# First version of the fused DLRM tower kernel: embedding look-up by one-hot matmul and indirect gather, pairwise dot products, and a three-layer MLP

A Trainium2 kernel in raw Bass, reviewed for correctness before it was run.

## The reference

~~~python
import numpy as np
import jax
import jax.numpy as jnp
def _softmax(x, axis=-1):
    return jax.nn.softmax(x, axis=axis)
def _gelu(x):
    return jax.nn.gelu(x, approximate=True)
def _silu(x):
    return jax.nn.silu(x)
def _sigmoid(x):
    return jax.nn.sigmoid(x)
def _layernorm(x, axis=-1, eps=1e-05):
    m = jnp.mean(x, axis=axis, keepdims=True)
    v = jnp.var(x, axis=axis, keepdims=True)
    return (x - m) / jnp.sqrt(v + eps)
def _scatter_add(tgt, idx, src, axis=0):
    return tgt.at[idx].add(src)
def _segment_sum(src, seg, n):
    return jax.ops.segment_sum(src, seg, n)
kernel_name = 'mk_dlrm_tower_d1_rec_r8_57714a'
def setup_inputs(seed: int=0):
    np.random.seed(seed)
    _w = jnp.asarray
    def _rec_inputs():
        import jax
        import jax.numpy as jnp
        _tk = jax.random.key(seed)
        ids = jnp.stack([jax.random.randint(jax.random.fold_in(_tk, 200 + f), (2048,), 0, v, jnp.int32) for f, v in enumerate([1000, 1250, 1250, 1250, 1000, 1250, 12500, 125000, 1000, 12500, 1000, 1250, 1000, 1250, 1250, 1250, 1000, 1000, 12500, 12500, 1250, 1000, 1000, 12500, 1000, 12500])], axis=1)
        tbl_0 = 0.05 * jax.random.normal(jax.random.fold_in(_tk, 500 + 0), (1000, 128), jnp.float32)
        tbl_1 = 0.05 * jax.random.normal(jax.random.fold_in(_tk, 500 + 1), (1250, 128), jnp.float32)
        tbl_2 = 0.05 * jax.random.normal(jax.random.fold_in(_tk, 500 + 2), (1250, 128), jnp.float32)
        tbl_3 = 0.05 * jax.random.normal(jax.random.fold_in(_tk, 500 + 3), (1250, 128), jnp.float32)
        tbl_4 = 0.05 * jax.random.normal(jax.random.fold_in(_tk, 500 + 4), (1000, 128), jnp.float32)
        tbl_5 = 0.05 * jax.random.normal(jax.random.fold_in(_tk, 500 + 5), (1250, 128), jnp.float32)
        tbl_6 = 0.05 * jax.random.normal(jax.random.fold_in(_tk, 500 + 6), (12500, 128), jnp.float32)
        tbl_7 = 0.05 * jax.random.normal(jax.random.fold_in(_tk, 500 + 7), (125000, 128), jnp.float32)
        tbl_8 = 0.05 * jax.random.normal(jax.random.fold_in(_tk, 500 + 8), (1000, 128), jnp.float32)
        tbl_9 = 0.05 * jax.random.normal(jax.random.fold_in(_tk, 500 + 9), (12500, 128), jnp.float32)
        tbl_10 = 0.05 * jax.random.normal(jax.random.fold_in(_tk, 500 + 10), (1000, 128), jnp.float32)
        tbl_11 = 0.05 * jax.random.normal(jax.random.fold_in(_tk, 500 + 11), (1250, 128), jnp.float32)
        tbl_12 = 0.05 * jax.random.normal(jax.random.fold_in(_tk, 500 + 12), (1000, 128), jnp.float32)
        tbl_13 = 0.05 * jax.random.normal(jax.random.fold_in(_tk, 500 + 13), (1250, 128), jnp.float32)
        tbl_14 = 0.05 * jax.random.normal(jax.random.fold_in(_tk, 500 + 14), (1250, 128), jnp.float32)
        tbl_15 = 0.05 * jax.random.normal(jax.random.fold_in(_tk, 500 + 15), (1250, 128), jnp.float32)
        tbl_16 = 0.05 * jax.random.normal(jax.random.fold_in(_tk, 500 + 16), (1000, 128), jnp.float32)
        tbl_17 = 0.05 * jax.random.normal(jax.random.fold_in(_tk, 500 + 17), (1000, 128), jnp.float32)
        tbl_18 = 0.05 * jax.random.normal(jax.random.fold_in(_tk, 500 + 18), (12500, 128), jnp.float32)
        tbl_19 = 0.05 * jax.random.normal(jax.random.fold_in(_tk, 500 + 19), (12500, 128), jnp.float32)
        tbl_20 = 0.05 * jax.random.normal(jax.random.fold_in(_tk, 500 + 20), (1250, 128), jnp.float32)
        tbl_21 = 0.05 * jax.random.normal(jax.random.fold_in(_tk, 500 + 21), (1000, 128), jnp.float32)
        tbl_22 = 0.05 * jax.random.normal(jax.random.fold_in(_tk, 500 + 22), (1000, 128), jnp.float32)
        tbl_23 = 0.05 * jax.random.normal(jax.random.fold_in(_tk, 500 + 23), (12500, 128), jnp.float32)
        tbl_24 = 0.05 * jax.random.normal(jax.random.fold_in(_tk, 500 + 24), (1000, 128), jnp.float32)
        tbl_25 = 0.05 * jax.random.normal(jax.random.fold_in(_tk, 500 + 25), (12500, 128), jnp.float32)
        _rk = jax.random.fold_in(_tk, 7)
        r_dense_features = -0.000520686 + 1.00062 * jax.random.normal(jax.random.fold_in(_rk, 101), (2048, 128), jnp.float32)
        W_top1 = 0.0405887 * jax.random.normal(jax.random.fold_in(_tk, 801), (607, 512), jnp.float32)
        W_top2 = 0.0441942 * jax.random.normal(jax.random.fold_in(_tk, 802), (512, 256), jnp.float32)
        W_top3 = 0.0625 * jax.random.normal(jax.random.fold_in(_tk, 803), (256, 1), jnp.float32)
        b_top1 = jnp.zeros((512,), jnp.float32)
        b_top2 = jnp.zeros((256,), jnp.float32)
        return (r_dense_features, ids, tbl_0, tbl_1, tbl_2, tbl_3, tbl_4, tbl_5, tbl_6, tbl_7, tbl_8, tbl_9, tbl_10, tbl_11, tbl_12, tbl_13, tbl_14, tbl_15, tbl_16, tbl_17, tbl_18, tbl_19, tbl_20, tbl_21, tbl_22, tbl_23, tbl_24, tbl_25, W_top1, b_top1, W_top2, b_top2, W_top3)
    r_dense_features, ids, tbl_0, tbl_1, tbl_2, tbl_3, tbl_4, tbl_5, tbl_6, tbl_7, tbl_8, tbl_9, tbl_10, tbl_11, tbl_12, tbl_13, tbl_14, tbl_15, tbl_16, tbl_17, tbl_18, tbl_19, tbl_20, tbl_21, tbl_22, tbl_23, tbl_24, tbl_25, W_top1, b_top1, W_top2, b_top2, W_top3 = _rec_inputs()
    def _L0_rec_setup():
        import jax, jax.numpy as jnp
        import numpy as np
        B, F, D = (2048, 26, 128)
        key = jax.random.key(seed)
        k1, k2 = jax.random.split(key)
        dense_features = jax.random.normal(k1, (B, D), dtype=jnp.float32)
        sparse_values = jax.random.normal(k2, (B, F, D), dtype=jnp.float32)
        return {'dense_features': dense_features, 'sparse_values': sparse_values}
    _L0_rec_all = _L0_rec_setup()
    _L0_rec_in = {k: v for k, v in _L0_rec_all.items() if k in ()}
    del _L0_rec_all
    return {'r_dense_features': r_dense_features, 'ids': ids, 'tbl_0': tbl_0, 'tbl_1': tbl_1, 'tbl_2': tbl_2, 'tbl_3': tbl_3, 'tbl_4': tbl_4, 'tbl_5': tbl_5, 'tbl_6': tbl_6, 'tbl_7': tbl_7, 'tbl_8': tbl_8, 'tbl_9': tbl_9, 'tbl_10': tbl_10, 'tbl_11': tbl_11, 'tbl_12': tbl_12, 'tbl_13': tbl_13, 'tbl_14': tbl_14, 'tbl_15': tbl_15, 'tbl_16': tbl_16, 'tbl_17': tbl_17, 'tbl_18': tbl_18, 'tbl_19': tbl_19, 'tbl_20': tbl_20, 'tbl_21': tbl_21, 'tbl_22': tbl_22, 'tbl_23': tbl_23, 'tbl_24': tbl_24, 'tbl_25': tbl_25, 'W_top1': W_top1, 'b_top1': b_top1, 'W_top2': W_top2, 'b_top2': b_top2, 'W_top3': W_top3}
def reference(r_dense_features, ids, tbl_0, tbl_1, tbl_2, tbl_3, tbl_4, tbl_5, tbl_6, tbl_7, tbl_8, tbl_9, tbl_10, tbl_11, tbl_12, tbl_13, tbl_14, tbl_15, tbl_16, tbl_17, tbl_18, tbl_19, tbl_20, tbl_21, tbl_22, tbl_23, tbl_24, tbl_25, W_top1, b_top1, W_top2, b_top2, W_top3):
    import jax
    import jax.numpy as jnp
    def _L0_rec_ref(dense_features, sparse_values):
        import jax, jax.numpy as jnp
        import numpy as np
        B, F, D = (2048, 26, 128)
        sd = jnp.einsum('bfd,bd->bf', sparse_values, dense_features)
        ss = jnp.einsum('bfd,bgd->bfg', sparse_values, sparse_values)
        iu, ju = jnp.triu_indices(F, k=1)
        pairs = ss[:, iu, ju]
        return jnp.concatenate([dense_features, sd, pairs], axis=1)
    e = jnp.stack([tbl_0[ids[:, 0]], tbl_1[ids[:, 1]], tbl_2[ids[:, 2]], tbl_3[ids[:, 3]], tbl_4[ids[:, 4]], tbl_5[ids[:, 5]], tbl_6[ids[:, 6]], tbl_7[ids[:, 7]], tbl_8[ids[:, 8]], tbl_9[ids[:, 9]], tbl_10[ids[:, 10]], tbl_11[ids[:, 11]], tbl_12[ids[:, 12]], tbl_13[ids[:, 13]], tbl_14[ids[:, 14]], tbl_15[ids[:, 15]], tbl_16[ids[:, 16]], tbl_17[ids[:, 17]], tbl_18[ids[:, 18]], tbl_19[ids[:, 19]], tbl_20[ids[:, 20]], tbl_21[ids[:, 21]], tbl_22[ids[:, 22]], tbl_23[ids[:, 23]], tbl_24[ids[:, 24]], tbl_25[ids[:, 25]]], axis=1)
    z = _L0_rec_ref(r_dense_features, e)
    z = z.reshape(z.shape[0], -1)
    h = jnp.concatenate([z, r_dense_features], axis=1)
    h = jnp.maximum(h @ W_top1 + b_top1, 0.0)
    h = jnp.maximum(h @ W_top2 + b_top2, 0.0)
    y = h @ W_top3
    return y
_drawn_inputs = setup_inputs
def setup_inputs(seed=0):
    import zlib
    import numpy as np
    out = dict(_drawn_inputs(seed))
    spreads = {'b_top1': (0.0, 0.1), 'b_top2': (0.0, 0.1)}
    factors = {}
    for name, (base, spread) in spreads.items():
        noise = np.random.default_rng([zlib.crc32(name.encode()), seed]).standard_normal(out[name].shape)
        drawn = base * np.exp(spread * noise) if base else spread * noise
        out[name] = jnp.asarray(drawn.astype(out[name].dtype))
    for name, factor in factors.items():
        out[name] = (out[name] * factor).astype(out[name].dtype)
    return out
~~~

## The kernel

A first version; none has passed the check yet.

The kernel computes the whole recommendation tower in eight tiles of 256 samples. Six 1000-row tables stay in SBUF as three bf16 parts and are read by one-hot matmuls, while the other twenty fields are gathered by indirect DMA and transposed on the tensor engine. Four samples share one Gram matmul. The upper-triangle pairs are moved by DMA into the layout of the first MLP layer, whose two dense-feature weight blocks are summed once up front. The MLP runs one tile behind, so that all engines overlap under hand-written semaphores.

~~~python
from contextlib import ExitStack
import numpy as np
import concourse.bass as bass
from concourse import mybir
P = 128
BATCH = 2048
D = 128
FIELDS = 26
FEATURES = FIELDS + 1
TILE = 256
TILES = BATCH // TILE
SUBS = TILE // P
H1, H2 = 512, 256
ONE_HOT = [0, 4, 8, 10, 12, 16]
GATHERED = [f for f in range(FIELDS) if f not in ONE_HOT]
OH = len(ONE_HOT)
OH_ROWS = 1000
CHUNKS = 8
OH_P = OH_ROWS // CHUNKS
PARTS = 3
GATHERS = len(GATHERED)
WEIGHT_LOADS = 8
GROUP = 4
GROUPS = len(GATHERED) // GROUP
assert GROUPS * GROUP == len(GATHERED)
TURNS = SUBS * GROUPS
FPAD = 32
QUAD = 4
COLS = FEATURES - 1
QUADS = TILE // QUAD
PER = 8
GRAMS = QUADS // PER
ORDER = [0] + [1 + f for f in ONE_HOT] + [1 + f for f in GATHERED]
PAIRS = FEATURES * COLS // 2
PAIR_CHUNKS = -(-PAIRS // P)
def pair_start(i):
    return i * COLS - i * (i - 1) // 2
def weight_rows():
    rows = []
    for i in range(FEATURES):
        for j in range(i + 1, FEATURES):
            a, b = sorted((ORDER[i], ORDER[j]))
            rows.append(D + pair_start(a) + b - a - 1)
    return rows + list(range(D)) + list(range(D + PAIRS, 2 * D + PAIRS))
def row_moves():
    moves = []
    for i in range(COLS):
        j, n = i + 1, COLS - i
        while n:
            at = pair_start(i) + j - i - 1
            k = min(n, P - at % P)
            moves.append((i, j, k, at // P, at % P))
            j, n = j + k, n - k
    return moves
MOVES = row_moves()
F32 = mybir.dt.float32
BF16 = mybir.dt.bfloat16
F16 = mybir.dt.float16
I32 = mybir.dt.int32
ALU = mybir.AluOpType
ACT = mybir.ActivationFunctionType
L1_BLOCKS = H1 // P
L2_BLOCKS = H2 // P
MLP_USES = L1_BLOCKS + L2_BLOCKS + 1
def build(nc, x_t, ids_gather, ids_one_hot, tables, w1, b1, w2, b2, w3, out):
    with ExitStack() as ctx:
        def sb(name, shape, dt=F32):
            return ctx.enter_context(nc.sbuf_tensor(name, shape, dt))
        def psum(name, shape):
            return ctx.enter_context(nc.psum_tensor(name, shape, F32))
        def sem(name):
            return ctx.enter_context(nc.semaphore(name))
        ident = sb("ident", [P, P])
        select = sb("select", [P, OH, P], F16)
        row_i = sb("row_i", [P, CHUNKS], I32)
        row_f = sb("row_f", [P, CHUNKS])
        table_parts = sb("table_parts", [P, PARTS, OH, CHUNKS, D], BF16)
        idx = [sb(f"idx{b}", [P, SUBS, GATHERS], I32) for b in range(2)]
        oh_ids = sb("oh_ids", [OH, BATCH], I32)
        oh_ids_h = sb("oh_ids_h", [P, BATCH], F16)
        one_hot = sb("one_hot", [P, 2, CHUNKS, TILE], BF16)
        x_sb = sb("x_sb", [P, BATCH])
        rows = sb("rows", [P, 2, SUBS, GATHERS, D])
        ET = sb("ET", [P, QUADS, QUAD, FPAD])
        gram = sb("gram", [P, COLS, TILE])
        z = [sb(f"z{b}", [P, PAIR_CHUNKS, TILE]) for b in range(2)]
        w1_sb = sb("w1_sb", [P, PAIR_CHUNKS + 1, H1])
        w1_again = sb("w1_again", [P, H1])
        w2_sb = sb("w2_sb", [P, L1_BLOCKS, H2])
        w3_sb = sb("w3_sb", [P, L2_BLOCKS])
        b1_sb = sb("b1_sb", [P, L1_BLOCKS])
        b2_sb = sb("b2_sb", [P, L2_BLOCKS])
        h1 = sb("h1", [P, L1_BLOCKS, TILE])
        h2 = sb("h2", [P, L2_BLOCKS, TILE])
        y = [sb(f"y{b}", [1, TILE]) for b in range(2)]
        table_f32 = gram[:, :, :].rearrange("p j b -> p (j b)")[:, 0:OH * CHUNKS * D]
        table_f32 = table_f32.rearrange("p (t c d) -> p t c d", t=OH, c=CHUNKS)
        ps_turn = psum("ps_turn", [P, 2, GROUP, P])
        ps_gram = psum("ps_gram", [P, 2, PER, P])
        ps_ids = psum("ps_ids", [P, 2, TILE])
        ps_acc = psum("ps_acc", [P, 2, TILE])
        idx_in = [sem(f"idx_in{b}") for b in range(2)]
        oh_ids_in = sem("oh_ids_in")
        x_in = sem("x_in")
        rows_in = [[[sem(f"rows_in{b}_{s}_{g}") for g in range(GROUPS)] for s in range(SUBS)] for b in range(2)]
        w_in = sem("w_in")
        table_in = [sem(f"table_in{t}") for t in range(OH)]
        zeroed = sem("zeroed")
        consts = sem("consts")
        row_f_done = sem("row_f_done")
        ids_zero = sem("ids_zero")
        ids_cast = sem("ids_cast")
        part_hi = sem("part_hi")
        rest_1 = sem("rest_1")
        part_mid = sem("part_mid")
        part_lo = sem("part_lo")
        w1_summed = sem("w1_summed")
        ids_spread = sem("ids_spread")
        one_hot_done = sem("one_hot_done")
        look_done = sem("look_done")
        look_out = sem("look_out")
        turned = [sem(f"turned{b}") for b in range(2)]
        turn_out = sem("turn_out")
        x_out = sem("x_out")
        gram_done = sem("gram_done")
        gram_out_dve = sem("gram_out_dve")
        gram_out_act = sem("gram_out_act")
        z_in = sem("z_in")
        acc_done = sem("acc_done")
        acc_out = sem("acc_out")
        z_read = [sem(f"z_read{b}") for b in range(2)]
        y_out = [sem(f"y_out{b}") for b in range(2)]
        def gram_block(g, s):
            at = s * QUADS + g * PER
            return (gram[0:COLS, :, at:at + PER],
                    ps_gram[s * FPAD:s * FPAD + COLS, g % 2, :, s * COLS:(s + 1) * COLS].rearrange("i q j -> i j q"))
        block = ctx.enter_context(nc.Block())
        @block.sync
        def _(sp):
            def load_idx(first, b):
                sp.dma_start(idx[b][:, :, :], ids_gather[bass.ds(first, TILE), :].rearrange(
                    "(s p) f -> p s f", p=P)).then_inc(idx_in[b], 16)
            def next_idx(i, u, b):
                first = sp.snap((i + 2) * TILE)
                sp.wait_ge(turned[b], TURNS * (u + 1))
                load_idx(first, b)
            def move_pairs(i, u, b):
                copies = sp.snap(2 * GRAMS * (i + 1))
                sp.wait_ge(z_read[b], u)
                sp.wait_ge(gram_out_act, copies)
                sp.wait_ge(gram_out_dve, copies)
                for row, j, k, c, p in MOVES:
                    sp.dma_start(z[b][p:p + k, c, :], gram[row:row + 1, j - 1:j - 1 + k, :]).then_inc(z_in, 16)
            load_idx(0, 0)
            load_idx(TILE, 1)
            sp.dma_start(oh_ids[:, :], ids_one_hot).then_inc(oh_ids_in, 16)
            for t in range(OH):
                sp.dma_start(table_f32[0:OH_P, t, :, :], tables[ONE_HOT[t]].rearrange(
                    "(p c) d -> p c d", c=CHUNKS)).then_inc(table_in[t], 16)
            sp.dma_start(x_sb[:, :], x_t).then_inc(x_in, 16)
            for c in range(PAIR_CHUNKS):
                k = min(P, PAIRS - c * P)
                sp.dma_start(w1_sb[0:k, c, :], w1[c * P:c * P + k, :]).then_inc(w_in, 16)
            sp.dma_start(w1_sb[:, PAIR_CHUNKS, :], w1[PAIRS:PAIRS + D, :]).then_inc(w_in, 16)
            sp.dma_start(w1_again[:, :], w1[PAIRS + D:PAIRS + 2 * D, :]).then_inc(w_in, 16)
            sp.dma_start(w2_sb[:, :, :], w2.rearrange("(c p) n -> p c n", p=P)).then_inc(w_in, 16)
            sp.dma_start(w3_sb[:, :], w3).then_inc(w_in, 16)
            sp.dma_start(b1_sb[:, :], b1).then_inc(w_in, 16)
            sp.dma_start(b2_sb[:, :], b2).then_inc(w_in, 16)
            with sp.Fori(0, TILES // 2 - 1) as u:
                for b in range(2):
                    next_idx(2 * u + b, u, b)
                    move_pairs(2 * u + b, u, b)
            for b in range(2):
                move_pairs(TILES - 2 + b, TILES // 2 - 1, b)
        @block.gpsimd
        def _(pool):
            pool.memset(ident[:, :], 0.0).then_inc(zeroed, 1)
            pool.memset(select[:, :, :], 0.0).then_inc(zeroed, 1)
            pool.memset(ET[:, :, :, FEATURES:FPAD], 0.0).then_inc(consts, 1)
            pool.iota(row_i[:, :], pattern=[[1, CHUNKS]], base=0, channel_multiplier=CHUNKS).then_inc(consts, 1)
            pool.wait_ge(zeroed, 2)
            pool.affine_select(out=ident[:, :], in_=ident[:, :], compare_op=ALU.not_equal, fill=1.0, base=0,
                               pattern=[[-1, P]], channel_multiplier=1).then_inc(consts, 1)
            pool.affine_select(out=select[:, :, :], in_=select[:, :, :], compare_op=ALU.not_equal, fill=1.0,
                               base=0, pattern=[[-1, OH], [0, P]], channel_multiplier=1).then_inc(consts, 1)
            with pool.Fori(0, TILES // 2) as u:
                for b in range(2):
                    pool.wait_ge(idx_in[b], 16 * (u + 1))
                    pool.wait_ge(consts, 4)
                    pool.wait_ge(turned[b], TURNS * u)
                    for s in range(SUBS):
                        for n, f in enumerate(GATHERED):
                            pool.indirect_dma_start(
                                out=rows[:, b, s, n, :], out_offset=None, in_=tables[f],
                                in_offset=bass.IndirectOffsetOnAxis(ap=idx[b][:, s, n:n + 1], axis=0),
                            ).then_inc(rows_in[b][s][n // GROUP], 16)
        @block.vector
        def _(dve):
            dve.memset(oh_ids_h[:, :], 0.0).then_inc(ids_zero, 1)
            dve.wait_ge(consts, 4)
            dve.tensor_copy(row_f[:, :], row_i[:, :]).then_inc(row_f_done, 1)
            dve.wait_ge(oh_ids_in, 16)
            dve.wait_ge(ids_zero, 1)
            dve.tensor_copy(oh_ids_h[0:OH, :], oh_ids[:, :]).then_inc(ids_cast, 1)
            for t in range(OH):
                dve.wait_ge(part_hi, t + 1)
                dve.tensor_tensor(table_f32[0:OH_P, t, :, :], table_f32[0:OH_P, t, :, :],
                                  table_parts[0:OH_P, 0, t, :, :], ALU.subtract).then_inc(rest_1, 1)
                dve.wait_ge(part_mid, t + 1)
                dve.tensor_tensor(table_parts[0:OH_P, 2, t, :, :], table_f32[0:OH_P, t, :, :],
                                  table_parts[0:OH_P, 1, t, :, :], ALU.subtract).then_inc(part_lo, 1)
            dve.wait_ge(w_in, 16 * WEIGHT_LOADS)
            dve.tensor_tensor(w1_sb[:, PAIR_CHUNKS, :], w1_sb[:, PAIR_CHUNKS, :], w1_again[:, :],
                              ALU.add).then_inc(w1_summed, 1)
            dve.wait_ge(row_f_done, 1)
            def one_hots(i):
                for t in range(OH):
                    dve.wait_ge(ids_spread, OH * i + t + 1)
                    dve.wait_ge(look_done, OH * i + (t - 1 if t >= 2 else 0))
                    dve.tensor_tensor(
                        one_hot[0:OH_P, t % 2, :, :],
                        ps_ids[0:OH_P, t % 2, :].unsqueeze(1).to_broadcast([OH_P, CHUNKS, TILE]),
                        row_f[0:OH_P, :].unsqueeze(2).to_broadcast([OH_P, CHUNKS, TILE]),
                        ALU.is_equal).then_inc(one_hot_done, 1)
            def gram_out(i):
                dve.wait_ge(z_in, 16 * len(MOVES) * i)
                for g in range(GRAMS):
                    dve.wait_ge(gram_done, GRAMS * i + g + 1)
                    for s in (0, 1):
                        dve.tensor_copy(*gram_block(g, s)).then_inc(gram_out_dve, 1)
            with dve.Fori(0, TILES) as i:
                one_hots(i)
                gram_out(i)
        @block.scalar
        def _(act):
            for t in range(OH):
                act.wait_ge(table_in[t], 16)
                act.activation(table_parts[0:OH_P, 0, t, :, :], table_f32[0:OH_P, t, :, :], ACT.Copy).then_inc(part_hi, 1)
                act.wait_ge(rest_1, t + 1)
                act.activation(table_parts[0:OH_P, 1, t, :, :], table_f32[0:OH_P, t, :, :], ACT.Copy).then_inc(part_mid, 1)
            act.wait_ge(x_in, 16)
            act.wait_ge(w_in, 16 * WEIGHT_LOADS)
            act.wait_ge(part_lo, OH)
            def features(i):
                act.wait_ge(gram_done, GRAMS * i)
                act.activation(ET[:, :, :, 0].rearrange("d q s -> d s q"), x_sb[:, bass.ds(i * TILE, TILE)].rearrange(
                    "d (s q) -> d s q", s=QUAD), ACT.Copy).then_inc(x_out, 1)
                for t in range(OH):
                    act.wait_ge(look_done, OH * i + t + 1)
                    act.activation(ET[:, :, :, 1 + t].rearrange("d q s -> d s q"),
                                   ps_acc[:, t % 2, :].rearrange("d (s q) -> d s q", s=QUAD), ACT.Copy).then_inc(look_out, 1)
            def turn_out_(i, u, b):
                for s in range(SUBS):
                    for g in range(GROUPS):
                        n = s * GROUPS + g
                        act.wait_ge(turned[b], TURNS * u + n + 1)
                        f = 1 + OH + g * GROUP
                        part = slice(s * QUAD // SUBS, (s + 1) * QUAD // SUBS)
                        act.activation(ET[:, :, part, f:f + GROUP].rearrange("d q s f -> d f s q"),
                                       ps_turn[:, n % 2, :, :].rearrange("d f (s q) -> d f s q", q=QUADS), ACT.Copy).then_inc(turn_out, 1)
            def gram_out(i):
                act.wait_ge(z_in, 16 * len(MOVES) * i)
                for g in range(GRAMS):
                    act.wait_ge(gram_done, GRAMS * i + g + 1)
                    for s in (2, 3):
                        act.activation(*gram_block(g, s), ACT.Copy).then_inc(gram_out_act, 1)
            def mlp_out(i, u, b):
                for m in range(L1_BLOCKS):
                    act.wait_ge(acc_done, MLP_USES * i + m + 1)
                    act.activation(h1[:, m, :], ps_acc[:, m % 2, :], ACT.Relu,
                                   bias=b1_sb[:, m:m + 1]).then_inc(acc_out, 1)
                for m in range(L2_BLOCKS):
                    act.wait_ge(acc_done, MLP_USES * i + L1_BLOCKS + m + 1)
                    act.activation(h2[:, m, :], ps_acc[:, (L1_BLOCKS + m) % 2, :], ACT.Relu,
                                   bias=b2_sb[:, m:m + 1]).then_inc(acc_out, 1)
                act.wait_ge(acc_done, MLP_USES * (i + 1))
                act.wait_ge(y_out[b], 16 * u)
                act.activation(y[b][:, :], ps_acc[0:1, (MLP_USES - 1) % 2, :], ACT.Copy).then_inc(acc_out, 1)
                act.wait_ge(acc_out, MLP_USES * (i + 1))
                act.dma_start(out[bass.ds(i * TILE, TILE), :].rearrange("b o -> o b"), y[b][:, :]).then_inc(y_out[b], 16)
            def tile(i, u, b, lag=True):
                features(i)
                turn_out_(i, u, b)
                gram_out(i)
                if lag:
                    mlp_out(i - 1, u - 1 + b, 1 - b)
            tile(0, 0, 0, lag=False)
            with act.Fori(0, TILES // 2 - 1) as k:
                tile(2 * k + 1, k, 1)
                tile(2 * k + 2, k + 1, 0)
            tile(TILES - 1, TILES // 2 - 1, 1)
            mlp_out(TILES - 1, TILES // 2 - 1, 1)
            for b in range(2):
                act.wait_ge(y_out[b], 16 * TILES // 2)
        @block.tensor
        def _(pe):
            def spread_ids(i, t):
                pe.wait_ge(one_hot_done, OH * i + (t - 1 if t >= 2 else 0))
                pe.matmul(ps_ids[0:OH_P, t % 2, :], select[:, t, 0:OH_P], oh_ids_h[:, bass.ds(i * TILE, TILE)],
                          start=True, stop=True).then_inc(ids_spread, 1)
            def look_up(i, first):
                spread_ids(i, 0)
                spread_ids(i, 1)
                for t in range(OH):
                    pe.wait_ge(one_hot_done, OH * i + t + 1)
                    if t >= 2:
                        pe.wait_ge(look_out, OH * i + t - 1)
                    elif not first:
                        pe.wait_ge(acc_out, MLP_USES * (i - 1))
                    for c in range(CHUNKS):
                        for part in range(PARTS):
                            last = pe.matmul(ps_acc[:, t % 2, :], table_parts[0:OH_P, part, t, c, :],
                                             one_hot[0:OH_P, t % 2, c, :], start=(c == 0 and part == 0),
                                             stop=(c == CHUNKS - 1 and part == PARTS - 1))
                    last.then_inc(look_done, 1)
                    if t + 2 < OH:
                        spread_ids(i, t + 2)
            def turn(i, u, b):
                for s in range(SUBS):
                    for g in range(GROUPS):
                        n = s * GROUPS + g
                        pe.wait_ge(turn_out, TURNS * i + (n - 1 if n >= 2 else 0))
                        pe.wait_ge(rows_in[b][s][g], 16 * GROUP * (u + 1))
                        for k in range(GROUP):
                            last = pe.transpose(ps_turn[:, n % 2, k, :], rows[:, b, s, g * GROUP + k, :], ident[:, :])
                        last.then_inc(turned[b], 1)
            def grams(i):
                pe.wait_ge(x_out, i + 1)
                pe.wait_ge(look_out, OH * (i + 1))
                pe.wait_ge(turn_out, TURNS * (i + 1))
                for g in range(GRAMS):
                    pe.wait_ge(gram_out_dve, 2 * (GRAMS * i + (g - 1 if g >= 2 else 0)))
                    pe.wait_ge(gram_out_act, 2 * (GRAMS * i + (g - 1 if g >= 2 else 0)))
                    for q in range(PER):
                        quad = ET[:, g * PER + q, :, :]
                        last = pe.matmul(ps_gram[:, g % 2, q, 0:QUAD * COLS], quad, quad[:, :, 1:FEATURES],
                                         start=True, stop=True)
                    last.then_inc(gram_done, 1)
            def mlp(i, b, after_look):
                for m in range(L1_BLOCKS):
                    if m >= 2:
                        pe.wait_ge(acc_out, MLP_USES * i + m - 1)
                    elif after_look:
                        pe.wait_ge(look_out, OH * (i + 2))
                    else:
                        pe.wait_ge(acc_out, MLP_USES * i)
                    w = slice(m * P, (m + 1) * P)
                    pe.matmul(ps_acc[:, m % 2, :], w1_sb[:, PAIR_CHUNKS, w], x_sb[:, bass.ds(i * TILE, TILE)],
                              start=True, stop=False)
                    if m == 0:
                        pe.wait_ge(z_in, 16 * len(MOVES) * (i + 1))
                    for c in range(PAIR_CHUNKS):
                        k = min(P, PAIRS - c * P)
                        last = pe.matmul(ps_acc[:, m % 2, :], w1_sb[0:k, c, w], z[b][0:k, c, :],
                                         start=False, stop=(c == PAIR_CHUNKS - 1))
                    last.then_inc(acc_done, 1)
                for m in range(L2_BLOCKS):
                    n = L1_BLOCKS + m
                    pe.wait_ge(acc_out, MLP_USES * i + (L1_BLOCKS if m == 0 else n - 1))
                    for c in range(L1_BLOCKS):
                        last = pe.matmul(ps_acc[:, n % 2, :], w2_sb[:, c, m * P:(m + 1) * P], h1[:, c, :],
                                         start=(c == 0), stop=(c == L1_BLOCKS - 1))
                        if m == 0 and c == 0:
                            last.then_inc(z_read[b], 1)
                    last.then_inc(acc_done, 1)
                n = MLP_USES - 1
                pe.wait_ge(acc_out, MLP_USES * i + n)
                for c in range(L2_BLOCKS):
                    last = pe.matmul(ps_acc[0:1, n % 2, :], w3_sb[:, c:c + 1], h2[:, c, :],
                                     start=(c == 0), stop=(c == L2_BLOCKS - 1))
                last.then_inc(acc_done, 1)
            def tile(i, u, b, lag=True):
                look_up(i, first=not lag)
                turn(i, u, b)
                grams(i)
                if lag:
                    mlp(i - 1, 1 - b, True)
            pe.wait_ge(consts, 4)
            pe.wait_ge(ids_cast, 1)
            pe.wait_ge(x_in, 16)
            pe.wait_ge(w_in, 16 * WEIGHT_LOADS)
            pe.wait_ge(part_lo, OH)
            pe.wait_ge(w1_summed, 1)
            tile(0, 0, 0, lag=False)
            with pe.Fori(0, TILES // 2 - 1) as k:
                tile(2 * k + 1, k, 1)
                tile(2 * k + 2, k + 1, 0)
            tile(TILES - 1, TILES // 2 - 1, 1)
            mlp(TILES - 1, 1, False)
def kernel(**inputs):
    import concourse.bacc as bacc
    from concourse.bass_utils import run_bass_kernel_spmd
    nc = bacc.Bacc("TRN2", target_bir_lowering=False, num_devices=1)
    arrays = {}
    def given(name, array):
        arrays[name] = np.ascontiguousarray(array)
        return nc.dram_tensor(name, arrays[name].shape, mybir.dt.from_np(arrays[name].dtype), kind="ExternalInput").ap()
    ids = np.asarray(inputs["ids"])
    x_t = given("x_t", np.asarray(inputs["r_dense_features"]).T)
    ids_gather = given("ids_gather", ids[:, GATHERED])
    ids_one_hot = given("ids_one_hot", ids[:, ONE_HOT].T)
    tables = [given(f"tbl_{f}", np.asarray(inputs[f"tbl_{f}"])) for f in range(FIELDS)]
    w1 = given("w1", np.asarray(inputs["W_top1"])[weight_rows()])
    b1 = given("b1", np.asarray(inputs["b_top1"]).reshape(L1_BLOCKS, P).T)
    w2 = given("w2", np.asarray(inputs["W_top2"]))
    b2 = given("b2", np.asarray(inputs["b_top2"]).reshape(L2_BLOCKS, P).T)
    w3 = given("w3", np.asarray(inputs["W_top3"]).reshape(L2_BLOCKS, P).T)
    out = nc.dram_tensor("out", (BATCH, 1), F32, kind="ExternalOutput").ap()
    build(nc, x_t, ids_gather, ids_one_hot, tables, w1, b1, w2, b2, w3, out)
    r = run_bass_kernel_spmd(nc, [arrays], core_ids=[0])
    return r.results[0]["out"]
~~~

## The check

The check is the build for the chip, then a run in the instruction-level simulator with its race detector on. The run must end, and the outputs must be finite and agree with the reference within bounds. The ways it can end:

A. it passes
B. a data race: two accesses to the same memory (SBUF, PSUM or DRAM) that nothing orders, a PSUM bank conflict among them
C. a semaphore race: a wait that different increments can meet, or an increment or clear that is not ordered with a wait and can change what the wait sees
D. deadlock or hang: instructions wait on each other for ever, whether the build finds the cycle, the simulator stops, or the run times out
E. NaN or inf turns up in an output or on the way
F. wrong values: finite, but they differ from the reference by more than the check allows
G. a read of memory that was never written or still holds another tile's data, or an access out of bounds
H. the build refuses the kernel: no space, an operand or instruction that the hardware rules do not allow, or a check of the builder such as low-precision accumulation
I. the chip stops the program with an error

## The review, before the run

**Weight loads (least trust).** Every weight DMA on the sync queue increments `w_in` by 16. The loop `for c in range(PAIR_CHUNKS)` issues three. Then come `w1_sb[:, PAIR_CHUNKS, :]`, `w1_again`, `w2_sb`, `w3_sb`, `b1_sb` and `b2_sb`, which makes nine DMAs and a final value of 144.

The constant is `WEIGHT_LOADS = 8`, so vector, scalar and tensor engines all wait for `16 * WEIGHT_LOADS` = 128. No later wait on `w_in` covers the rest.

The nine DMAs are issued back to back with no wait between them. The Trainium skill's "DMA: Bandwidth & Descriptors" says completion is not FIFO per issuing engine and that engine increments of several DMAs can fill one count together. Any eight loads, or a mix of partial ones, can therefore meet the wait.

The tensor engine reaches this wait soon after `x_in`, while the weight loads may still be landing. The ninth increment is unordered with the wait. The same gap leaves the reads of `w1_again`, `w2_sb` and `b2_sb` without a guaranteed order. Values would probably still be right in simulated time, because the table splitting takes far longer than the loads. A race detector does not need wrong values.

**PSUM banks.** `ps_turn` takes 2 banks, `ps_gram` 4, `ps_ids` 1 and `ps_acc` 1, so all eight are used. Both halves of `ps_acc` (2 × 256 × 4 B = 2 KiB) lie in one bank, and the same holds for `ps_ids`.

While the scalar engine copies `ps_acc[:, t % 2, :]` for t=0, the tensor engine writes the other half for t=1. The semaphores order halves, not banks. The skill's "PSUM — Partial Sum Buffer" calls this a collision per bank and quadrant. This is a second real hazard, but it comes later than the weight wait.

`ps_gram` is better: its halves are separate bank pairs. Vector reads quadrants 0–1 and scalar reads 2–3.

**Other semaphores.**
- `consts`: four Pool increments, waited at 4. `zeroed`: two, waited at 2.
- `z_in`: 28 moves per tile. The moves of tile i+1 wait for `gram_out_*`, which waited for all moves of tile i, so counts are unambiguous.
- `rows_in`: 4 × 16 per group and trip. The next gathers wait on `turned[b]`.
- `idx_in`: reloaded only after `TURNS * (u + 1)`, which follows the gathers.
- `acc_out`: 7 per tile. The waits `MLP_USES * i + m - 1`, `+ L1_BLOCKS` and `+ n` match the slot parity.
- `y_out`: one store per trip for each buffer, final wait 64.

**Deadlock.** The tensor engine runs look-up, turn, Gram, then the previous MLP. Scalar mirrors that order. `move_pairs(i)` needs `z_read[b] >= u`, which `mlp(i-2)` supplies during tile i-1. No cycle was found.

**Buffer reuse.** `table_f32` aliases `gram`. Scalar waits for `part_lo` and vector for `part_mid` before `gram` is overwritten. `ET` is rewritten after `gram_done >= GRAMS * i`.

**Space.** The SBUF tensors sum to 197,024 bytes per partition, under the roughly 208 KiB the skill's SBUF page gives as usable.

**Uninitialised reads.** The padding columns `FEATURES:FPAD` of `ET` are zeroed. `oh_ids_h` is zeroed on all partitions before rows 0–5 are filled. The third weight chunk uses only its 95 loaded rows.

**Layout.** Sample `s * 64 + q` is consistent across the `x_sb` copy, the look-up, the transposes and `gram_block`. Table row `p * 8 + c` equals the iota value. `weight_rows` maps the permuted pairs to rows 128–478 and the dense blocks to 0–127 and 479–606.

**Numerics.** Three bf16 parts hold the fp32 table almost exactly. Ids below 1000 are exact in fp16. The remaining matmuls are fp32.

**Builder.** The pair move has destination `[k, 256]` and source `[1, k, 256]`, with equal element counts. A strict shape check could refuse it, though this is unlikely.

The wait at 128 against nine unordered loads comes first in time and fits a semaphore race most directly. The same gap or the shared banks could instead be reported as a data race.

Chances: A 4%, B 25%, C 58%, D 3%, E 1%, F 1%, G 2%, H 5%, I 1%.

Forecast: C

## The result

The version failed with a semaphore race.

~~~text
SemaphoreRace: PE (I-1142) waits for semaphore $124 w_in >= 128, which can be met by SP (I-62) (incremented it to 16), SP (I-63) (incremented it to 32), SP (I-64) (incremented it to 48), SP (I-65) (incremented it to 64), SP (I-66) (incremented it to 80), SP (I-67) (incremented it to 96), SP (I-68) (incremented it to 112), SP (I-69) (incremented it to 128) and also by SP (I-63) (incremented it to 32), SP (I-64) (incremented it to 48), SP (I-65) (incremented it to 64), SP (I-66) (incremented it to 80), SP (I-67) (incremented it to 96), SP (I-68) (incremented it to 112), SP (I-69) (incremented it to 128), SP (I-70) (incremented it to 144): on hardware the wait may pass after either.
~~~

## The repair

A later version passed the same check. Against the failing version:

~~~diff
--- before.py
+++ after.py
@@ -19,11 +19,13 @@
 OH_P = OH_ROWS // CHUNKS
 PARTS = 3
 GATHERS = len(GATHERED)
-WEIGHT_LOADS = 8
+WEIGHT_LOADS = 9
 GROUP = 4
 GROUPS = len(GATHERED) // GROUP
 assert GROUPS * GROUP == len(GATHERED)
 TURNS = SUBS * GROUPS
+TURN_SLOTS = 4
+BANK = 512
 FPAD = 32
 QUAD = 4
 COLS = FEATURES - 1
@@ -95,10 +97,11 @@
         y = [sb(f"y{b}", [1, TILE]) for b in range(2)]
         table_f32 = gram[:, :, :].rearrange("p j b -> p (j b)")[:, 0:OH * CHUNKS * D]
         table_f32 = table_f32.rearrange("p (t c d) -> p t c d", t=OH, c=CHUNKS)
-        ps_turn = psum("ps_turn", [P, 2, GROUP, P])
-        ps_gram = psum("ps_gram", [P, 2, PER, P])
-        ps_ids = psum("ps_ids", [P, 2, TILE])
-        ps_acc = psum("ps_acc", [P, 2, TILE])
+        ps_blocks = psum("ps_blocks", [P, TURN_SLOTS * GROUP, P])
+        ps_turn = ps_blocks[:, :, :].rearrange("p (slot k) b -> p slot k b", k=GROUP)
+        ps_gram = ps_blocks[:, :, :].rearrange("p (slot q) c -> p slot q c", q=PER)
+        ps_ids = psum("ps_ids", [P, 2, BANK])
+        ps_acc = psum("ps_acc", [P, 2, BANK])
         idx_in = [sem(f"idx_in{b}") for b in range(2)]
         oh_ids_in = sem("oh_ids_in")
         x_in = sem("x_in")
@@ -146,9 +149,9 @@
                 load_idx(first, b)
             def move_pairs(i, u, b):
                 copies = sp.snap(2 * GRAMS * (i + 1))
-                sp.wait_ge(z_read[b], u)
                 sp.wait_ge(gram_out_act, copies)
                 sp.wait_ge(gram_out_dve, copies)
+                sp.wait_ge(z_read[b], u)
                 for row, j, k, c, p in MOVES:
                     sp.dma_start(z[b][p:p + k, c, :], gram[row:row + 1, j - 1:j - 1 + k, :]).then_inc(z_in, 16)
             load_idx(0, 0)
@@ -184,11 +187,16 @@
                                pattern=[[-1, P]], channel_multiplier=1).then_inc(consts, 1)
             pool.affine_select(out=select[:, :, :], in_=select[:, :, :], compare_op=ALU.not_equal, fill=1.0,
                                base=0, pattern=[[-1, OH], [0, P]], channel_multiplier=1).then_inc(consts, 1)
+            landed = [pool.alloc_register(f"landed{b}") for b in range(2)]
+            for b in range(2):
+                pool.reg_mov(landed[b], 16)
             with pool.Fori(0, TILES // 2) as u:
                 for b in range(2):
-                    pool.wait_ge(idx_in[b], 16 * (u + 1))
+                    count = pool.snap(landed[b])
+                    pool.wait_ge(turned[b], TURNS * u)
+                    pool.wait_ge(idx_in[b], count)
+                    pool.reg_add(landed[b], landed[b], 16)
                     pool.wait_ge(consts, 4)
-                    pool.wait_ge(turned[b], TURNS * u)
                     for s in range(SUBS):
                         for n, f in enumerate(GATHERED):
                             pool.indirect_dma_start(
@@ -220,7 +228,7 @@
                     dve.wait_ge(look_done, OH * i + (t - 1 if t >= 2 else 0))
                     dve.tensor_tensor(
                         one_hot[0:OH_P, t % 2, :, :],
-                        ps_ids[0:OH_P, t % 2, :].unsqueeze(1).to_broadcast([OH_P, CHUNKS, TILE]),
+                        ps_ids[0:OH_P, t % 2, 0:TILE].unsqueeze(1).to_broadcast([OH_P, CHUNKS, TILE]),
                         row_f[0:OH_P, :].unsqueeze(2).to_broadcast([OH_P, CHUNKS, TILE]),
                         ALU.is_equal).then_inc(one_hot_done, 1)
             def gram_out(i):
@@ -249,7 +257,7 @@
                 for t in range(OH):
                     act.wait_ge(look_done, OH * i + t + 1)
                     act.activation(ET[:, :, :, 1 + t].rearrange("d q s -> d s q"),
-                                   ps_acc[:, t % 2, :].rearrange("d (s q) -> d s q", s=QUAD), ACT.Copy).then_inc(look_out, 1)
+                                   ps_acc[:, t % 2, 0:TILE].rearrange("d (s q) -> d s q", s=QUAD), ACT.Copy).then_inc(look_out, 1)
             def turn_out_(i, u, b):
                 for s in range(SUBS):
                     for g in range(GROUPS):
@@ -258,7 +266,7 @@
                         f = 1 + OH + g * GROUP
                         part = slice(s * QUAD // SUBS, (s + 1) * QUAD // SUBS)
                         act.activation(ET[:, :, part, f:f + GROUP].rearrange("d q s f -> d f s q"),
-                                       ps_turn[:, n % 2, :, :].rearrange("d f (s q) -> d f s q", q=QUADS), ACT.Copy).then_inc(turn_out, 1)
+                                       ps_turn[:, n % TURN_SLOTS, :, :].rearrange("d f (s q) -> d f s q", q=QUADS), ACT.Copy).then_inc(turn_out, 1)
             def gram_out(i):
                 act.wait_ge(z_in, 16 * len(MOVES) * i)
                 for g in range(GRAMS):
@@ -268,15 +276,15 @@
             def mlp_out(i, u, b):
                 for m in range(L1_BLOCKS):
                     act.wait_ge(acc_done, MLP_USES * i + m + 1)
-                    act.activation(h1[:, m, :], ps_acc[:, m % 2, :], ACT.Relu,
+                    act.activation(h1[:, m, :], ps_acc[:, m % 2, 0:TILE], ACT.Relu,
                                    bias=b1_sb[:, m:m + 1]).then_inc(acc_out, 1)
                 for m in range(L2_BLOCKS):
                     act.wait_ge(acc_done, MLP_USES * i + L1_BLOCKS + m + 1)
-                    act.activation(h2[:, m, :], ps_acc[:, (L1_BLOCKS + m) % 2, :], ACT.Relu,
+                    act.activation(h2[:, m, :], ps_acc[:, (L1_BLOCKS + m) % 2, 0:TILE], ACT.Relu,
                                    bias=b2_sb[:, m:m + 1]).then_inc(acc_out, 1)
                 act.wait_ge(acc_done, MLP_USES * (i + 1))
                 act.wait_ge(y_out[b], 16 * u)
-                act.activation(y[b][:, :], ps_acc[0:1, (MLP_USES - 1) % 2, :], ACT.Copy).then_inc(acc_out, 1)
+                act.activation(y[b][:, :], ps_acc[0:1, (MLP_USES - 1) % 2, 0:TILE], ACT.Copy).then_inc(acc_out, 1)
                 act.wait_ge(acc_out, MLP_USES * (i + 1))
                 act.dma_start(out[bass.ds(i * TILE, TILE), :].rearrange("b o -> o b"), y[b][:, :]).then_inc(y_out[b], 16)
             def tile(i, u, b, lag=True):
@@ -297,7 +305,7 @@
         def _(pe):
             def spread_ids(i, t):
                 pe.wait_ge(one_hot_done, OH * i + (t - 1 if t >= 2 else 0))
-                pe.matmul(ps_ids[0:OH_P, t % 2, :], select[:, t, 0:OH_P], oh_ids_h[:, bass.ds(i * TILE, TILE)],
+                pe.matmul(ps_ids[0:OH_P, t % 2, 0:TILE], select[:, t, 0:OH_P], oh_ids_h[:, bass.ds(i * TILE, TILE)],
                           start=True, stop=True).then_inc(ids_spread, 1)
             def look_up(i, first):
                 spread_ids(i, 0)
@@ -310,7 +318,7 @@
                         pe.wait_ge(acc_out, MLP_USES * (i - 1))
                     for c in range(CHUNKS):
                         for part in range(PARTS):
-                            last = pe.matmul(ps_acc[:, t % 2, :], table_parts[0:OH_P, part, t, c, :],
+                            last = pe.matmul(ps_acc[:, t % 2, 0:TILE], table_parts[0:OH_P, part, t, c, :],
                                              one_hot[0:OH_P, t % 2, c, :], start=(c == 0 and part == 0),
                                              stop=(c == CHUNKS - 1 and part == PARTS - 1))
                     last.then_inc(look_done, 1)
@@ -320,10 +328,14 @@
                 for s in range(SUBS):
                     for g in range(GROUPS):
                         n = s * GROUPS + g
-                        pe.wait_ge(turn_out, TURNS * i + (n - 1 if n >= 2 else 0))
+                        if n >= TURN_SLOTS:
+                            pe.wait_ge(turn_out, TURNS * i + n + 1 - TURN_SLOTS)
+                        elif n == 0:
+                            pe.wait_ge(gram_out_dve, 2 * GRAMS * i)
+                            pe.wait_ge(gram_out_act, 2 * GRAMS * i)
                         pe.wait_ge(rows_in[b][s][g], 16 * GROUP * (u + 1))
                         for k in range(GROUP):
-                            last = pe.transpose(ps_turn[:, n % 2, k, :], rows[:, b, s, g * GROUP + k, :], ident[:, :])
+                            last = pe.transpose(ps_turn[:, n % TURN_SLOTS, k, :], rows[:, b, s, g * GROUP + k, :], ident[:, :])
                         last.then_inc(turned[b], 1)
             def grams(i):
                 pe.wait_ge(x_out, i + 1)
@@ -346,20 +358,20 @@
                     else:
                         pe.wait_ge(acc_out, MLP_USES * i)
                     w = slice(m * P, (m + 1) * P)
-                    pe.matmul(ps_acc[:, m % 2, :], w1_sb[:, PAIR_CHUNKS, w], x_sb[:, bass.ds(i * TILE, TILE)],
+                    pe.matmul(ps_acc[:, m % 2, 0:TILE], w1_sb[:, PAIR_CHUNKS, w], x_sb[:, bass.ds(i * TILE, TILE)],
                               start=True, stop=False)
                     if m == 0:
                         pe.wait_ge(z_in, 16 * len(MOVES) * (i + 1))
                     for c in range(PAIR_CHUNKS):
                         k = min(P, PAIRS - c * P)
-                        last = pe.matmul(ps_acc[:, m % 2, :], w1_sb[0:k, c, w], z[b][0:k, c, :],
+                        last = pe.matmul(ps_acc[:, m % 2, 0:TILE], w1_sb[0:k, c, w], z[b][0:k, c, :],
                                          start=False, stop=(c == PAIR_CHUNKS - 1))
                     last.then_inc(acc_done, 1)
                 for m in range(L2_BLOCKS):
                     n = L1_BLOCKS + m
                     pe.wait_ge(acc_out, MLP_USES * i + (L1_BLOCKS if m == 0 else n - 1))
                     for c in range(L1_BLOCKS):
-                        last = pe.matmul(ps_acc[:, n % 2, :], w2_sb[:, c, m * P:(m + 1) * P], h1[:, c, :],
+                        last = pe.matmul(ps_acc[:, n % 2, 0:TILE], w2_sb[:, c, m * P:(m + 1) * P], h1[:, c, :],
                                          start=(c == 0), stop=(c == L1_BLOCKS - 1))
                         if m == 0 and c == 0:
                             last.then_inc(z_read[b], 1)
@@ -367,7 +379,7 @@
                 n = MLP_USES - 1
                 pe.wait_ge(acc_out, MLP_USES * i + n)
                 for c in range(L2_BLOCKS):
-                    last = pe.matmul(ps_acc[0:1, n % 2, :], w3_sb[:, c:c + 1], h2[:, c, :],
+                    last = pe.matmul(ps_acc[0:1, n % 2, 0:TILE], w3_sb[:, c:c + 1], h2[:, c, :],
                                      start=(c == 0), stop=(c == L2_BLOCKS - 1))
                 last.then_inc(acc_done, 1)
             def tile(i, u, b, lag=True):
~~~

## Which parts matter

Each of these was run through the same check:

- only the part of the repair at lines 22 to 101 (from `WEIGHT_LOADS = 8`) of the failing version: was refused by the build ("AssertionError: Failed to broadcast [[1024, 125], [1, 1], [1, 512]] to [125, 8, 256] /   line 413, in kernel: build(nc, x_t, ids_gather, ids_one_hot, tables, w1, b1, w2, b2, w3, out) /   line 201, in build: @block.vector")
- the repair without its part at lines 149 to 223 (from `sp.wait_ge(z_read[b], u)`) of the failing version: was refused by the build ("AssertionError: Failed to broadcast [[1024, 125], [1, 1], [1, 512]] to [125, 8, 256] /   line 417, in kernel: build(nc, x_t, ids_gather, ids_one_hot, tables, w1, b1, w2, b2, w3, out) /   line 201, in build: @block.vector")
- the repair without its part at lines 252 to 271 (from `ps_acc[:, t % 2, :].rearrange("d (s q) -> d s q", s=QUAD), ACT.Copy).t`) of the failing version: was refused by the build ("AssertionError: activation free size mismatch: AP[0] has 256 elements per partition, AP[1] has 512 elements per partition /   line 243, in build: @block.scalar /   line 296, in _: tile(0, 0, 0, lag=False)")
- the repair without its part at lines 275 to 300 (from `act.activation(h2[:, m, :], ps_acc[:, (L1_BLOCKS + m) % 2, :], ACT.Rel`) of the failing version: was refused by the build ("AssertionError: activation free size mismatch: AP[0] has 256 elements per partition, AP[1] has 512 elements per partition /   line 243, in build: @block.scalar /   line 298, in _: tile(2 * k + 1, k, 1)")
- the repair without its part at lines 313 to 349 (from `last = pe.matmul(ps_acc[:, t % 2, :], table_parts[0:OH_P, part, t, c, `) of the failing version: was refused by the build ("AssertionError: matmul output free dimension mismatch: expected 256 (rhs free dimension), but got 512 /   line 304, in build: @block.tensor /   line 393, in _: tile(0, 0, 0, lag=False)")
- the repair without its part at lines 355 to 370 (from `last = pe.matmul(ps_acc[:, m % 2, :], w1_sb[0:k, c, w], z[b][0:k, c, :`) of the failing version: was refused by the build ("AssertionError: matmul output free dimension mismatch: expected 256 (rhs free dimension), but got 512 /   line 304, in build: @block.tensor /   line 399, in _: tile(2 * k + 1, k, 1)")

## Why

The constant `WEIGHT_LOADS = 8` disagrees with the number of loads that raise `w_in`. `PAIRS` is 27 × 26 / 2 = 351, so `PAIR_CHUNKS` is 3, and `for c in range(PAIR_CHUNKS)` issues three DMAs. Six more follow, into `w1_sb[:, PAIR_CHUNKS, :]`, `w1_again`, `w2_sb`, `w3_sb`, `b1_sb` and `b2_sb`. That makes nine increments of 16, with a final value of 144.

The vector, scalar and tensor engines all wait for `16 * WEIGHT_LOADS`, which is 128. The nine DMAs are issued back to back from the sync engine with no wait between them, so nothing fixes the order in which they land.

The message is this arithmetic. I-62 to I-70 are nine increments, to 16, 32 and so on up to 144. PE's wait at 128 is met by eight of them. The tool prints two such sets: I-62 to I-69, and I-63 to I-70. In the first set the ninth load, `b2_sb`, may still be in flight. In the second it is the first load, chunk 0 of `w1_sb`.

PE is the engine named. In code order its `w_in` wait stands behind only `consts`, `ids_cast` and `x_in`. The vector engine's wait on the same value stands behind the whole table-splitting loop, and the scalar engine's stands behind its half of that loop. That fits PE being reported first, but the message does not give a reason.

The line that removes this fault is `WEIGHT_LOADS = 9`. All three waits then ask for 144, which `w_in` reaches only when all nine loads have landed. No other increment of `w_in` exists. This is a cure and does not merely silence the check, because the readers now wait for every load.

No other line of the repair touches `w_in` or its waits.

- The PSUM lines (`BANK = 512`, `TURN_SLOTS = 4`, `ps_blocks`, the `0:TILE` slices and the new waits in `turn`) give each half of `ps_ids` and `ps_acc` a 2 KiB bank of its own. To stay within eight banks, `ps_turn` and `ps_gram` become views of the same four banks.
- The sync lines move `sp.wait_ge(z_read[b], u)` behind the two copy waits.
- The Pool lines put the `turned[b]` wait first and keep the `idx_in` target in a register.

The runs of parts do not separate these. All six were refused by the build over shapes, with 512 elements meeting 256. They failed because the PSUM declarations and the slices that use them must change together. Each of the six contained `WEIGHT_LOADS = 9`, yet none reached the simulator, so none shows whether the race is gone with that line alone.

The smallest change that the message supports is `WEIGHT_LOADS = 9` by itself (not run). Whether the checker would then have stopped at the shared banks of `ps_acc` and `ps_ids`, at the reordered waits, elsewhere or nowhere is not settled.

## On a chip

The fault could do harm on a chip. The Trainium skill, under "DMA: Bandwidth & Descriptors", says completion is not FIFO per issuing engine and that increments of DMAs in flight on one semaphore can fill a count together, so the wait may pass with a weight or bias load incomplete and its consumer could read old bytes without any error. Whether a load would really be that late behind the table splitting, which PE also awaits through `part_lo`, is not shown.

## The review in hindsight

The forecast was right, and the deciding step was to count the DMAs on `w_in` instead of trusting the constant's name: "nine DMAs and a final value of 144" against waits at 128. It also looked for a later wait that would cover the gap, found none, and named the tensor engine as the one that reaches the wait early, which is the engine in the message.

One sentence was narrower than the fault. "The same gap leaves the reads of `w1_again`, `w2_sb` and `b2_sb` without a guaranteed order" lists three buffers, while any of the nine loads can be the missing one. The tool's second set leaves out chunk 0 of `w1_sb`. The review's own "Any eight loads" already covered this.

The shared bank of `ps_acc` was reported as a second hazard. The repair does separate those halves, but no run shows the checker's verdict on the shared bank.

## What to carry to other kernels

When one semaphore collects several loads, count every `then_inc` on it, expanding loops with real numbers, and compare the total with each wait's target. A target below the total is a race when the loads are issued without waits between them, because the Trainium skill's DMA page gives no completion order. Derive such a constant from the list of loads, or count again whenever a load is added.
